# Expert phase: weight loads split into column pieces with a semaphore per expert, and token-row loads moved from the gpsimd queue to the sync queue

A Trainium2 kernel in raw Bass, reviewed for correctness before it was run.

## The reference

~~~python
import numpy as np
import jax
import jax.numpy as jnp
def _softmax(x, axis=-1):
    return jax.nn.softmax(x, axis=axis)
def _gelu(x):
    return jax.nn.gelu(x, approximate=True)
def _silu(x):
    return jax.nn.silu(x)
def _sigmoid(x):
    return jax.nn.sigmoid(x)
def _layernorm(x, axis=-1, eps=1e-05):
    m = jnp.mean(x, axis=axis, keepdims=True)
    v = jnp.var(x, axis=axis, keepdims=True)
    return (x - m) / jnp.sqrt(v + eps)
def _scatter_add(tgt, idx, src, axis=0):
    return tgt.at[idx].add(src)
def _segment_sum(src, seg, n):
    return jax.ops.segment_sum(src, seg, n)
kernel_name = 'mk_flamingo_gated_d1_seqx_r4_f23f47'
def setup_inputs(seed: int=0):
    np.random.seed(seed)
    _w = jnp.asarray
    def _rec_inputs():
        import jax
        import jax.numpy as jnp
        _rk = jax.random.key(seed)
        x = -0.0002928 + 1 * jax.random.normal(jax.random.fold_in(_rk, 1), (32, 112, 256), jnp.float32)
        _lenS = 112 - jax.random.randint(jax.random.fold_in(_rk, 7), (32,), 0, max(1, 112 // 4) + 1, jnp.int32)
        _lenS2 = 375 - jax.random.randint(jax.random.fold_in(_rk, 8), (32,), 0, max(1, 375 // 4) + 1, jnp.int32)
        _ctx_1024P = jax.random.normal(jax.random.fold_in(_rk, 11), (32, 16, 256), jnp.float32)
        _ctx_1024c = jax.random.dirichlet(jax.random.fold_in(_rk, 511), 0.3 * jnp.ones((16,), jnp.float32), (32, 375))
        _ctx_1024t = jnp.einsum('bsk,bkd->bsd', _ctx_1024c, _ctx_1024P)
        _ctx_1024t = _ctx_1024t * jax.lax.rsqrt(jnp.mean(jnp.square(_ctx_1024t)) + 1e-12) * 0.953939
        ctx_1024 = -1.39393e-06 + 0.999914 * (_ctx_1024t + 0.3 * jax.random.normal(jax.random.fold_in(_rk, 611), (32, 375, 256), jnp.float32))
        _g = jax.random.normal(jax.random.fold_in(_rk, 9001), (2, 1), jnp.float32)
        _g = jnp.sign(_g) * jnp.maximum(jnp.abs(_g), 1.0) + (_g == 0) * 1.0
        g_xattn = _g[0]
        g_ffn = _g[1]
        return (x, ctx_1024, g_xattn, g_ffn)
    x, ctx_1024, g_xattn, g_ffn = _rec_inputs()
    def _L0_xattn_setup():
        import jax, jax.numpy as jnp
        import numpy as np
        EMBED_DIM = 256
        NUM_HEADS = 16
        HEAD_DIM = EMBED_DIM // NUM_HEADS
        WINDOW = 128
        B, S_Q, S_K = (2, 512, 512)
        def apply_rope(x):
            Dh = x.shape[-1]
            half = Dh // 2
            pos = jnp.arange(x.shape[2], dtype=jnp.float32)
            inv_freq = 1.0 / 10000.0 ** (jnp.arange(0, half, dtype=jnp.float32) / half)
            ang = pos[:, None] * inv_freq[None, :]
            cos = jnp.cos(ang)[None, None, :, :].astype(x.dtype)
            sin = jnp.sin(ang)[None, None, :, :].astype(x.dtype)
            x1, x2 = (x[..., :half], x[..., half:])
            return jnp.concatenate([x1 * cos - x2 * sin, x1 * sin + x2 * cos], axis=-1)
        key = jax.random.key(seed)
        ks = jax.random.split(key, 11)
        scale = 1.0 / np.sqrt(EMBED_DIM)
        inp = {'query': jax.random.normal(ks[0], (B, S_Q, EMBED_DIM), jnp.float32), 'key': jax.random.normal(ks[1], (B, S_K, EMBED_DIM), jnp.float32), 'value': jax.random.normal(ks[2], (B, S_K, EMBED_DIM), jnp.float32), 'Wq': jax.random.normal(ks[3], (EMBED_DIM, EMBED_DIM), jnp.float32) * scale, 'bq': jnp.zeros((EMBED_DIM,), jnp.float32), 'Wk': jax.random.normal(ks[4], (EMBED_DIM, EMBED_DIM), jnp.float32) * scale, 'bk': jnp.zeros((EMBED_DIM,), jnp.float32), 'Wv': jax.random.normal(ks[5], (EMBED_DIM, EMBED_DIM), jnp.float32) * scale, 'bv': jnp.zeros((EMBED_DIM,), jnp.float32), 'Wo': jax.random.normal(ks[6], (EMBED_DIM, EMBED_DIM), jnp.float32) * scale, 'bo': jnp.zeros((EMBED_DIM,), jnp.float32)}
        return inp
    _L0_xattn_all = _L0_xattn_setup()
    _L0_xattn_in = {k: v for k, v in _L0_xattn_all.items() if k in ('Wq', 'bq', 'Wk', 'bk', 'Wv', 'bv', 'Wo', 'bo')}
    del _L0_xattn_all
    def _L0_ffn_setup():
        import jax, jax.numpy as jnp
        import numpy as np
        E, G, TOPK = (32, 16, 2)
        HID, INTER, A_INTER = (256, 512, 128)
        CAP_FACTOR = 1.25
        SCALE = 0.05
        def _stats(x):
            mean = x.mean(-1, keepdims=True)
            std = jnp.std(x, axis=-1, keepdims=True, ddof=1)
            mn = x.min(-1, keepdims=True)
            mx = x.max(-1, keepdims=True)
            l2 = jnp.linalg.norm(x, axis=-1, keepdims=True)
            sp = (jnp.abs(x) < 1e-06).astype(x.dtype).mean(-1, keepdims=True)
            return jnp.concatenate([mean, std, mn, mx, l2, sp], -1)
        key = jax.random.key(seed)
        ks = jax.random.split(key, 8)
        B, N = (4, 256)
        s = lambda k, shape, sc: jax.random.normal(k, shape, jnp.float32) * sc
        return {'x': jax.random.normal(ks[0], (B, N, HID), jnp.float32), 'r1_w': s(ks[1], (HID // 2, HID + 6), 0.02), 'r1_b': jnp.zeros((HID // 2,), jnp.float32), 'r2_w': s(ks[2], (E, HID // 2), 0.02), 'w_up': s(ks[3], (E, 2 * INTER, HID), 0.02), 'w_down': s(ks[4], (E, HID, INTER), 0.02), 'a_up': s(ks[5], (G, 2 * A_INTER, HID), 0.02), 'a_down': s(ks[6], (G, HID, A_INTER), 0.02)}
    _L0_ffn_all = _L0_ffn_setup()
    _L0_ffn_in = {k: v for k, v in _L0_ffn_all.items() if k in ('r1_w', 'r1_b', 'r2_w', 'w_up', 'w_down', 'a_up', 'a_down')}
    del _L0_ffn_all
    return {'x': x, 'ctx_1024': ctx_1024, 'g_xattn': g_xattn, 'g_ffn': g_ffn, 'L0_xattn_Wq': _L0_xattn_in['Wq'], 'L0_xattn_bq': _L0_xattn_in['bq'], 'L0_xattn_Wk': _L0_xattn_in['Wk'], 'L0_xattn_bk': _L0_xattn_in['bk'], 'L0_xattn_Wv': _L0_xattn_in['Wv'], 'L0_xattn_bv': _L0_xattn_in['bv'], 'L0_xattn_Wo': _L0_xattn_in['Wo'], 'L0_xattn_bo': _L0_xattn_in['bo'], 'L0_ffn_r1_w': _L0_ffn_in['r1_w'], 'L0_ffn_r1_b': _L0_ffn_in['r1_b'], 'L0_ffn_r2_w': _L0_ffn_in['r2_w'], 'L0_ffn_w_up': _L0_ffn_in['w_up'], 'L0_ffn_w_down': _L0_ffn_in['w_down'], 'L0_ffn_a_up': _L0_ffn_in['a_up'], 'L0_ffn_a_down': _L0_ffn_in['a_down']}
def reference(x, ctx_1024, g_xattn, g_ffn, L0_xattn_Wq, L0_xattn_bq, L0_xattn_Wk, L0_xattn_bk, L0_xattn_Wv, L0_xattn_bv, L0_xattn_Wo, L0_xattn_bo, L0_ffn_r1_w, L0_ffn_r1_b, L0_ffn_r2_w, L0_ffn_w_up, L0_ffn_w_down, L0_ffn_a_up, L0_ffn_a_down):
    import jax
    import jax.numpy as jnp
    def _L0_xattn_ref(query, key, value, Wq, bq, Wk, bk, Wv, bv, Wo, bo):
        import jax, jax.numpy as jnp
        import numpy as np
        EMBED_DIM = 256
        NUM_HEADS = 16
        HEAD_DIM = EMBED_DIM // NUM_HEADS
        WINDOW = 128
        B, S_Q, S_K = (2, 512, 512)
        def apply_rope(x):
            Dh = x.shape[-1]
            half = Dh // 2
            pos = jnp.arange(x.shape[2], dtype=jnp.float32)
            inv_freq = 1.0 / 10000.0 ** (jnp.arange(0, half, dtype=jnp.float32) / half)
            ang = pos[:, None] * inv_freq[None, :]
            cos = jnp.cos(ang)[None, None, :, :].astype(x.dtype)
            sin = jnp.sin(ang)[None, None, :, :].astype(x.dtype)
            x1, x2 = (x[..., :half], x[..., half:])
            return jnp.concatenate([x1 * cos - x2 * sin, x1 * sin + x2 * cos], axis=-1)
        Bq, Sq, D = query.shape
        Sk = key.shape[1]
        H, Dh = (NUM_HEADS, HEAD_DIM)
        def proj(x, W, b):
            return (x @ W.T + b).reshape(x.shape[0], x.shape[1], H, Dh).transpose(0, 2, 1, 3)
        q = apply_rope(proj(query, Wq, bq))
        k = apply_rope(proj(key, Wk, bk))
        v = proj(value, Wv, bv)
        q = q * Dh ** (-0.5)
        scores = jnp.einsum('bhqd,bhkd->bhqk', q, k)
        q_idx = jnp.arange(Sq)[:, None]
        kv_idx = jnp.arange(Sk)[None, :]
        rel = kv_idx - q_idx
        mask = (rel > 0) | (rel < -WINDOW)
        mask4 = mask[None, None, :, :]
        neg = jnp.finfo(scores.dtype).min
        scores = jnp.where(mask4, neg, scores)
        probs = jax.nn.softmax(scores, axis=-1)
        all_masked = jnp.all(mask4, axis=-1, keepdims=True)
        probs = jnp.where(all_masked, jnp.zeros((), probs.dtype), probs)
        out = jnp.einsum('bhqk,bhkd->bhqd', probs, v)
        out = out.transpose(0, 2, 1, 3).reshape(Bq, Sq, D)
        return out @ Wo.T + bo
    def _L0_ffn_ref(x, r1_w, r1_b, r2_w, w_up, w_down, a_up, a_down):
        import jax, jax.numpy as jnp
        import numpy as np
        E, G, TOPK = (32, 16, 2)
        HID, INTER, A_INTER = (256, 512, 128)
        CAP_FACTOR = 1.25
        SCALE = 0.05
        def _stats(x):
            mean = x.mean(-1, keepdims=True)
            std = jnp.std(x, axis=-1, keepdims=True, ddof=1)
            mn = x.min(-1, keepdims=True)
            mx = x.max(-1, keepdims=True)
            l2 = jnp.linalg.norm(x, axis=-1, keepdims=True)
            sp = (jnp.abs(x) < 1e-06).astype(x.dtype).mean(-1, keepdims=True)
            return jnp.concatenate([mean, std, mn, mx, l2, sp], -1)
        B, N, C = x.shape
        xf = x.reshape(-1, C)
        T = xf.shape[0]
        cap = int(CAP_FACTOR * T / E)
        ri = jnp.concatenate([xf, _stats(xf)], -1)
        h = jax.nn.gelu(ri @ r1_w.T + r1_b, approximate=False)
        probs = jax.nn.softmax(h @ r2_w.T, -1)
        topp, topi = jax.lax.top_k(probs, TOPK)
        wnorm = topp / topp.sum(-1, keepdims=True)
        eids = jnp.arange(E)
        hit = topi[..., None] == eids
        routed = hit.any(1)
        Wc = jnp.where(hit, wnorm[..., None], 0.0).sum(1)
        score = jnp.where(routed, probs, -jnp.inf)
        idx = jnp.argsort(-score, axis=0)[:cap].T
        valid = jnp.take_along_axis(routed.T, idx, 1)
        w = jnp.take_along_axis(Wc.T, idx, 1) * valid
        xe = xf[idx]
        up = jnp.einsum('eci,eji->ecj', xe, w_up)
        gate, upv = jnp.split(up, 2, axis=-1)
        hact = jax.nn.silu(gate) * upv
        ye = jnp.einsum('ecj,eoj->eco', hact, w_down)
        out = jnp.zeros((T, C), xf.dtype).at[idx.reshape(-1)].add((w[..., None] * ye).reshape(-1, C))
        Wmask = jnp.zeros((T, E), xf.dtype).at[idx, eids[:, None]].add(w)
        gw = SCALE * Wmask.reshape(T, G, E // G).sum(-1)
        aup = jnp.einsum('tc,gjc->tgj', xf, a_up)
        ag, av = jnp.split(aup, 2, axis=-1)
        ah = jax.nn.silu(ag) * av
        ay = jnp.einsum('tgj,goj->tgo', ah, a_down)
        out = out + jnp.einsum('tg,tgo->to', gw, ay)
        return out.reshape(B, N, C)
    x = x + jnp.tanh(g_xattn[0]) * _L0_xattn_ref(_layernorm(x, axis=-1), ctx_1024, ctx_1024, L0_xattn_Wq, L0_xattn_bq, L0_xattn_Wk, L0_xattn_bk, L0_xattn_Wv, L0_xattn_bv, L0_xattn_Wo, L0_xattn_bo)
    x = x + jnp.tanh(g_ffn[0]) * _L0_ffn_ref(_layernorm(x, axis=-1), L0_ffn_r1_w, L0_ffn_r1_b, L0_ffn_r2_w, L0_ffn_w_up, L0_ffn_w_down, L0_ffn_a_up, L0_ffn_a_down)
    return x
_drawn_inputs = setup_inputs
def setup_inputs(seed=0):
    import zlib
    import numpy as np
    out = dict(_drawn_inputs(seed))
    spreads = {'L0_xattn_bq': (0.0, 0.451),
     'L0_xattn_bk': (0.0, 0.8),
     'L0_xattn_bv': (0.0, 0.1),
     'L0_xattn_bo': (0.0, 0.1),
     'L0_ffn_r1_b': (0.0, 0.8)}
    factors = {'L0_ffn_r1_w': 6.894,
     'L0_ffn_r2_w': 6.897,
     'L0_ffn_w_up': 6.885,
     'L0_ffn_w_down': 6.885,
     'L0_ffn_a_up': 8.0,
     'L0_ffn_a_down': 8.0}
    for name, (base, spread) in spreads.items():
        noise = np.random.default_rng([zlib.crc32(name.encode()), seed]).standard_normal(out[name].shape)
        drawn = base * np.exp(spread * noise) if base else spread * noise
        out[name] = jnp.asarray(drawn.astype(out[name].dtype))
    for name, factor in factors.items():
        out[name] = (out[name] * factor).astype(out[name].dtype)
    return out
~~~

## The kernel before

This version passed the check below.

Parts that the change does not touch are left out, as marked.

~~~python
from contextlib import ExitStack
import numpy as np
import concourse.bass as bass
from concourse import mybir
F32 = mybir.dt.float32
BF16 = mybir.dt.bfloat16
I32 = mybir.dt.int32
ALU = mybir.AluOpType
ACT = mybir.ActivationFunctionType
X = mybir.AxisListType.X
NB, T, C = 32, 112, 256
NH, DH = 16, 16
WINDOW = 128
assert T <= WINDOW
GB = 4
NG = NB // GB
NT = GB * T
HU = 4
NU = NH // HU
GU = GB * NU
VE = DH + 1
NE, NGRP, INTER, AINTER = 32, 16, 512, 128
HID = 128
NST = 6
TOKENS = NB * T
CAP = int(1.25 * TOKENS / NE)
HC = CAP // 2
ROW = C + NE + 1
BIG = float(1 << 20)
NCH, CHB = 4, NB // 4
DIGITS, DBITS, ROUNDS, CANDS = 3, 10, 5, 3
WARM = 12
IDLE = {7: 12, 12: 18, 14: 2}
ABOVE = float(2 << DBITS)
KE = INTER // 128
KD = KE + 1
WE_COLS = 2 * 2 * INTER + KE * C
WA_COLS = 2 * 2 * AINTER + C
SCALE = 0.05
TAB = {}
_at = 0
for _name, _n in (("ident", 128), ("cos", T), ("sin", T), ("causal", T), ("lower", T), ("rev", NE),
                  ("slot0", NE), ("parity", 2), ("chunk", 128)):
    TAB[_name] = slice(_at, _at + _n)
    _at += _n
TAB_COLS = _at
# ... lines 47 to 63 left out
def search_table():
    cols = 1 + CANDS
    sign = np.array([1, 1, 1, -1], np.float32)
    steps = [4 ** (ROUNDS - 1 - r) for r in range(ROUNDS)] + [0]
    above = [sign * np.array([0] + [j * s - 0.5 for j in range(1, cols)]) for s in steps]
    t = np.zeros((128, (2 * ROUNDS + 3) * cols), np.float32)
    for r in range(ROUNDS):
        t[:, r * 2 * cols:(r * 2 + 1) * cols] = sign * steps[r]
        t[:, (r * 2 + 1) * cols:(r * 2 + 2) * cols] = above[r + 1]
    t[:, -3 * cols:-2 * cols] = sign + above[0]
    t[:, -2 * cols:-cols] = sign
    t[:, -cols:] = [0, CAP, CAP, 2 * CAP - TOKENS]
    return t
def wait(eng, sem, value):
# ... lines 78 to 99 left out
FRONT = [(0, "K", 0), (2, "K", 1), (3, "V", 0), (5, "X", 0), (6, "X", 1), (7, "Q", 0), (9, "Q", 1), (14, "V", 1)]
OUT = sorted([(NU * b + 8, "A", b) for b in range(GB)] + [(NU * b + 9, "O", b) for b in range(GB)])
ROUTE = [(GU + 10, "T", 0), (GU + 11, "T", 1), (GU + 14, "S", 0), (GU + 15, "H", 0)]
KINDS = (FRONT, OUT, ROUTE)
FIRST = (0, 0, 1)
STEPS = GU
TURN, WEIGH, ATT = 2, 3, 3
ROTATE = (1, 5, 8, 11)
LN1_STATS, LN1_APPLY = 0, 3
LN2_APPLY = 7
XF_STATS = {9: ("mean",), 11: ("zeros0",), 12: ("zeros1",), 13: ("min", "max")}
GELU, GELU_TAIL, SHIFTED = 0, 5, (5, 7)
LOGITS = {1: (0, 1), 2: (2, 3), 6: (4, 5)}
CHOOSE = {9: (0, 1), 10: (2,), 11: (3,), 12: (4, 5), 13: (6,), 14: (7,), 15: (8, 9)}
# ... lines 114 to 129 left out
BS, BT, BO, BM = (0, 1), (2, 3), 4, (5, 6, 7)
POOL_LINKS, DVE_LINKS = 22, 38
# ... lines 132 to 134 left out
def build(nc, d):
    ctx = ExitStack()
    with ctx:
        program(nc, d, ctx)
def program(nc, d, ctx):
    def sb(name, shape, dt=F32):
        return ctx.enter_context(nc.sbuf_tensor(name, shape, dt))
    def sem(name):
        return ctx.enter_context(nc.semaphore(name))
    tab = sb("tab", [128, TAB_COLS])
    ident = tab[:, TAB["ident"]]
    xf_all = sb("xf_all", [T, NB, ROW])
    hpre = sb("hpre", [HID, TOKENS])
    we = [[sb(f"we{s}{j}", [128, WE_COLS]) for j in range(2)] for s in range(2)]
    wa = [sb(f"wa{s}", [128, WA_COLS]) for s in range(2)]
    gates = sb("gates", [128, 4])
    r2t = sb("r2t", [HID, NE])
    banks = [ctx.enter_context(nc.psum_tensor(f"bank{i}", [128, 512], F32)) for i in range(8)]
    ARENA = 25440
# ... lines 154 to 199 left out
    st = take(T, [GB, NST])
    xft = we[1][0][:, 0:2 * NT].rearrange("p (c t) -> p c t", c=2)
    stt = we[1][0][0:NST, 2 * NT:3 * NT]
    pcos = [we[1][1][:, i * NT:(i + 1) * NT] for i in range(2)]
    spj = [we[1][0][0:T, 3 * NT + i * C:3 * NT + (i + 1) * C] for i in range(2)]
    used[0] = 0
    prb, w0, w1, h1, h2 = (take(T, [NB, NE]) for _ in range(5))
    sc = take(T, [CHB, NCH, NE])
    sc_flat = sc.rearrange("p j c e -> p (j c e)")
    col = [take(T, [NB]) for _ in range(8)]
    assert used[0] <= free_early
    w2, w3 = (take(T, [NB, NE]) for _ in range(2))
    se = take(128, [CHB * T])
    F16 = mybir.dt.float16
# ... lines 214 to 224 left out
    thd, thr = take(NE, [NE]), take(T, [NE])
    ge = take(T, [2, NE, NB], BF16)
    inc = take(T, [2, NE, NB], BF16)
    fresh = take(T, [2, NE, NB], BF16)
    lowb, onesb = take(T, [T], BF16), take(T, [T], BF16)
    ones = take(128, [T])
    dest = take(T, [2, NB], I32)
    used[0] = 0
    xr = [take(HC, [2, ROW]) for _ in range(4)]
    xet = [take(128, [2, CAP]) for _ in range(2)]
    th = [take(128, [CAP]) for _ in range(2)]
# ... lines 236 to 258 left out
    s_xft, s_ln2a = sem("xft_ready"), sem("xf_ready")
    s_zeros = sem("zeros_ready")
    s_dve, s_pool = sem("vector_chain"), sem("pool_chain")
    x_rows = d["x"].rearrange("(n p) c -> p n c", p=T)
    o_rows = d["out"][0:TOKENS, :].rearrange("(n p) c -> p n c", p=T)
    block = ctx.enter_context(nc.Block())
    plain = Plain(sem("waits_carried"))
    GV = {}
    for s, per in ((s_mv1, 1), (s_rs1, 1), (s_xn, 1), (s_xb, 1), (s_xnt, 2), (s_proj, 4), (s_rot, 4),
                   (s_rope, 4), (s_kz, 4 * GB), (s_v, 2), (s_s, GU), (s_mx, GU), (s_exp, GU), (s_ptr, GU),
                   (s_pte[0], GU // 2), (s_pte[1], GU // 2), (s_pv, GU), (s_att, GB),
                   (s_attt, GB), (s_x1, GB), (s_ln2, 1), (s_ln2a, 1), (s_mean, 1), (s_rs2, 1), (s_mv3, 1), (s_st, 1),
                   (s_xft, 3), (s_xout, 16), (s_xfc, 16)):
        GV[s] = per * NG
    GV[s_xfc] += 1
    for kind in range(3):
        GV[s_m[kind]] = NG * len(KINDS[kind])
        GV[s_mf[kind]] = FIRST[kind] + NG * len(KINDS[kind])
    def attention_done(eng):
        for s, v in GV.items():
            eng.wait_ge(s, v)
    def groups(eng_fori, body, chain=None, per_trip=0):
        body(-1, 1, True, False, False)
        body(0, 0, True, True, False)
        with eng_fori(0, (NG - 2) // 2) as i:
            if chain:
                chain.enter(i, per_trip)
            body(2 * i + 1, 1, True, True, True, i + 2)
            body(2 * i + 2, 0, True, True, True, i + 2)
            if chain:
                chain.leave((NG - 2) // 2)
        body(NG - 1, 1, False, True, True)
        body(NG, 0, False, False, True)
    def keep_warm(times, weights, data):
        for _ in range(times):
            nc.tensor.matmul(banks[BS[0]][0:T, 0:NT], weights, data, start=True, stop=True)
    w_sem = [sem("experts_in0"), sem("experts_in1")]
    s_xs, s_xr = sem("rows_dispatched"), [sem(f"xr_in{i}") for i in range(4)]
    s_added = sem("rows_added")
    def load_pair(p, slot):
        for j in range(2):
            nc.sync.dma_start(we[slot][j][:], d["w_experts"][2 * p + j]).then_inc(w_sem[slot], 16)
        nc.sync.dma_start(wa[slot][:], d["w_adapters"][p]).then_inc(w_sem[slot], 16)
    s_h, s_lg, s_sub, s_e = sem("gelu_ready"), sem("logits_ready"), sem("logits_shifted"), sem("exp_of_logits")
    s_dig, s_ones, s_scr, s_set = sem("digits_in"), sem("ones_ready"), sem("scores_by_token"), sem("scores_turned")
    s_cnt, s_tot, s_thd, s_thr = sem("chunk_counts"), sem("totals"), sem("thresholds"), sem("thresholds_spread")
    s_ge, s_inc, s_slot, s_dest = sem("compared"), sem("prefix_ready"), sem("slots_counted"), sem("destinations")
    s_cand, s_cmp = sem("candidates"), sem("scores_to_compare")
    s_share = sem("shares_ready")
    EARLY = (NG - 2) * GB
    LATE = slice(EARLY, NB)
    def gelu(g):
        h = hpre[:, g * NT:(g + 1) * NT]
        nc.scalar.activation(h, h, ACT.Gelu).then_inc(s_h, 1)
    def routing_scalar(act):
        def shifted_exp(rows, count):
            act.wait_ge(s_sub, count)
            nc.scalar.activation(w0[:, rows, :], w0[:, rows, :], ACT.Exp).then_inc(s_e, 1)
        attention_done(act)
        gelu(NG - 1)
        shifted_exp(LATE, 3)
        act.wait_ge(s_set, 1)
        nc.scalar.copy(se[:, 0:GB * T], banks[2][:, 0:GB * T])
        nc.scalar.copy(se[:, GB * T:], banks[3][:, 0:GB * T]).then_inc(s_set, 1)
        for k in range(DIGITS):
            with nc.scalar.Fori(0, ROUNDS) as r:
                act.wait_ge(s_cand, (ROUNDS + 1) * k + r + 1)
                nc.scalar.activation(junk[2], live[k], ACT.Sign, bias=cand[:, 3:4],
                                     accum_out=cnt[:, 2:3]).then_inc(s_cnt, 1)
    def logits(pe, rows, bank, start=0):
        for b in range(rows.start, rows.stop):
            pe.wait_ge(s_h, b // GB + 1)
            at = start + (b - rows.start) * NE
            last = nc.tensor.matmul(banks[bank][0:T, at:at + NE], hpre[:, b * T:(b + 1) * T], r2t[:],
                                    start=True, stop=True)
        last.then_inc(s_lg, 1)
    def routing_tensor(pe):
        attention_done(pe)
        logits(pe, LATE, BS[0])
# ... lines 338 to 341 left out
        last.then_inc(s_set, 1)
        with nc.tensor.Fori(0, DIGITS * ROUNDS) as r:
            pe.wait_ge(s_cnt, 2 * r + 2)
            nc.tensor.matmul(banks[4][:, 0:CANDS], tab[:, TAB["chunk"]], cnt, start=True, stop=True).then_inc(s_tot, 1)
        pe.wait_ge(s_thd, 1)
        pe.wait_ge(s_ones, 3)
        nc.tensor.matmul(banks[5][0:T, 0:NE], ones[0:NE], thd, start=True, stop=True).then_inc(s_thr, 1)
        part_of = lambda a, w, q: a[:, w, :, q * 16:(q + 1) * 16].rearrange("p e b -> p b e")
        pe.wait_ge(s_ge, 1)
        for w in range(2):
            for q in range(2):
                nc.tensor.matmul(banks[2 * w + q][0:T, :], lowb, part_of(ge, w, q), start=True, stop=False)
        pe.wait_ge(s_inc, 1)
        for q in range(2):
# ... lines 356 to 358 left out
            nc.tensor.matmul(banks[2 + q][0:T, :], onesb,
                             inc[:, 0, :, NB - 1].unsqueeze(1).to_broadcast([T, 16, NE]),
                             start=False, stop=True).then_inc(s_slot, 1)
    over_b = lambda a, n: a.unsqueeze(1).to_broadcast([T, n, NE])
    over_e = lambda a: a.unsqueeze(2).to_broadcast([T, a.shape[1], NE])
# ... lines 364 to 370 left out
    def choose(dve, link, rows, part, count):
# ... lines 372 to 392 left out
        elif part == 9:
            link(nc.vector.tensor_tensor(v, h1[:, rows, :], h2[:, rows, :], ALU.add))
            for chunk in range(rows.start // CHB, rows.stop // CHB):
                at = slice(chunk * CHB, (chunk + 1) * CHB)
                last = nc.vector.tensor_tensor(sc[:, :, chunk, :], prb[:, at, :], w1[:, at, :], ALU.mult)
            link(last)
# ... lines 399 to 408 left out
    def routing_vector(dve, link):
# ... lines 410 to 418 left out
        dve.wait_ge(s_set, 2)
        cols = 1 + CANDS
        def take_digit(k):
            shift = DBITS * (DIGITS - 1 - k)
# ... lines 423 to 428 left out
        for k in range(DIGITS):
            if k:
# ... lines 431 to 433 left out
                link(nc.vector.tensor_tensor(live[k], live[k], over, ALU.add))
            link(nc.vector.tensor_copy(cand, srt[:, 2 * ROUNDS * cols:(2 * ROUNDS + 1) * cols]))
            dve.sem_inc(s_cand, 1)
            for r in range(ROUNDS):
# ... lines 438 to 441 left out
                dve.sem_inc(s_cnt, 1)
                link(nc.vector.scalar_tensor_tensor(base, srt[:, (2 * ROUNDS + 1) * cols:(2 * ROUNDS + 2) * cols],
                                                    cand[:, 0:1], srt[:, (2 * r + 1) * cols:(2 * r + 2) * cols],
                                                    ALU.mult, ALU.add))
                if k == 0 and r in (0, 1):
# ... lines 447 to 454 left out
                link(nc.vector.scalar_tensor_tensor(reached, banks[4][:, 0:CANDS], 0.0,
                                                    srt[:, (2 * ROUNDS + 2) * cols + 1:(2 * ROUNDS + 3) * cols],
                                                    ALU.add, ALU.is_ge, accum_out=passed))
                link(nc.vector.scalar_tensor_tensor(cand, srt[:, 2 * r * cols:(2 * r + 1) * cols], passed, base,
                                                    ALU.mult, ALU.add))
                dve.sem_inc(s_cand, 1)
# ... lines 461 to 478 left out
        dve.sem_inc(s_ge, 1)
        flat = lambda a: a.rearrange("p w e b -> p (w e b)")
        link(nc.vector.tensor_tensor_scan(flat(inc), flat(fresh), flat(ge), 0.0, ALU.mult, ALU.add))
        dve.sem_inc(s_inc, 1)
        for c in range(NCH):
            rows = slice(c * CHB, (c + 1) * CHB)
            at = slice((c % 2) * CHB * NE, (c % 2 + 1) * CHB * NE)
            pg = banks[c // 2][0:T, at].rearrange("p (b e) -> p b e", e=NE)
            pq = banks[2 + c // 2][0:T, at].rearrange("p (b e) -> p b e", e=NE)
            if c % 2 == 0:
                dve.wait_ge(s_slot, c // 2 + 1)
            gec = [ge[:, w, :, rows].rearrange("p e b -> p b e") for w in range(2)]
            every = lambda a: a.unsqueeze(1).to_broadcast([T, CHB, NE])
            w0c, w1c, w2c = w0[:, rows, :], w1[:, rows, :], w2[:, rows, :]
            nc.vector.tensor_tensor(w0c, gec[0], pg, ALU.mult)
            nc.vector.tensor_tensor(w2c, gec[0], gec[1], ALU.add)
            link(nc.vector.tensor_tensor(w1c, gec[1], pq, ALU.mult))
            link(nc.vector.tensor_tensor(w0c, w0c, w1c, ALU.add))
            link(nc.vector.scalar_tensor_tensor(w1c, w2c, -BIG, w0c, ALU.mult, ALU.add))
            link(nc.vector.tensor_scalar(w2c, w0c, float(CAP), BIG, ALU.is_ge, ALU.mult))
            link(nc.vector.tensor_tensor(w1c, w1c, w2c, ALU.add))
            link(nc.vector.tensor_tensor(w1c, w1c, every(tab[0:T, TAB["slot0"]]), ALU.add))
            nc.vector.tensor_tensor(w0c, w1c, h1[:, rows, :], ALU.mult)
            link(nc.vector.tensor_tensor(w2c, w1c, h2[:, rows, :], ALU.mult))
            nc.vector.tensor_reduce(col[0][:, rows], w0c, X, ALU.add)
            link(nc.vector.tensor_reduce(col[1][:, rows], w2c, X, ALU.add))
            for k in range(2):
                last = nc.vector.tensor_copy(dest[:, k, rows], col[k][:, rows])
            link(last)
            dve.sem_inc(s_dest, 1)
    s_xet, s_xrt, s_up, s_th, s_hh, s_yt, s_yts, s_yw, s_yr = (sem(n) for n in (
        "xet_ready", "rows_turned", "up_done", "tanh_ready", "hidden_ready", "down_done", "yt_ready",
        "y_turned", "y_ready"))
    s_gs = sem("gated")
    LAST = NE - 4
    def experts_sync(sp):
        with nc.sync.Fori(0, NE // 4 - 1) as i:
            for s in range(2):
                sp.wait_ge(s_yt, 4 * i + 2 * s + 2)
                load_pair(2 * i + s + 2, s)
    def experts_pool(pool, link):
        attention_done(pool)
        link(nc.gpsimd.memset(fresh, 1.0))
        link(nc.gpsimd.memset(fresh[:, :, :, 0], 0.0))
        pool.wait_ge(s_set, 1)
        link(nc.gpsimd.tensor_tensor(w2, h1, h2, ALU.add))
        link(nc.gpsimd.tensor_scalar(w2, w2, -1.0, None, ALU.add))
        for chunk in range(NCH):
            link(nc.gpsimd.tensor_tensor(sc[:, :, chunk, :], sc[:, :, chunk, :],
                                         w2[:, chunk * CHB:(chunk + 1) * CHB, :], ALU.add))
        pool.sem_inc(s_cmp, 1)
        pool.wait_ge(s_share, 1)
        link(nc.gpsimd.tensor_tensor(prb, h1, over_e(col[4]), ALU.mult))
        link(nc.gpsimd.tensor_tensor(w3, h2, over_e(col[5]), ALU.mult))
        link(nc.gpsimd.tensor_tensor(xf_all[:, :, C:C + NE], prb, w3, ALU.add))
        pool.wait_ge(s_fo, 16 * (NE + 1))
        slots = d["slots_flat"]
        for b in range(NB):
            if b % CHB == 0:
                pool.wait_ge(s_dest, b // CHB + 1)
            for k in range(2):
                nc.gpsimd.indirect_dma_start(slots, bass.IndirectOffsetOnAxis(ap=dest[:, k, b:b + 1], axis=0),
                                             xf_all[:, b, :], None, bounds_check=NE * CAP - 1,
                                             oob_is_err=False).then_inc(s_xs, 16)
        pool.wait_ge(s_xs, 16 * 2 * NB)
        for e in range(4):
            nc.gpsimd.dma_start(xr[e], d["slots"][e]).then_inc(s_xr[e], 16)
        def expert(e, j, load=True):
            wait(pool, s_added, 32 * e)
            if load:
                plain(pool)
                slot = (j - 1) % 4
                nc.gpsimd.dma_start(xr[slot], d["slots"][e + 3]).then_inc(s_xr[slot], 16)
            pool.wait_ge(s_yr, e + 1)
            plain(pool)
            for h in range(2):
                nc.gpsimd.indirect_dma_start(d["out"], bass.IndirectOffsetOnAxis(
                    ap=xr[j][:, h, ROW - 1:ROW].bitcast(I32), axis=0), yr[j % 2][:, h, :], None,
                    compute_op=ALU.add).then_inc(s_added, 16)
        for j in range(4):
            expert(j, j, j > 0)
        with nc.gpsimd.Fori(1, NE // 4 - 1) as i:
            for j in range(4):
                expert(4 * i + j, j)
        for j in range(4):
            expert(NE - 4 + j, j, j == 0)
        pool.wait_ge(s_added, 32 * NE)
    def experts_scalar(act):
        def rows_turned(e, j):
            act.wait_ge(s_xrt, e + 1)
            nc.scalar.copy(xet[j % 2].rearrange("p c t -> p (c t)"), banks[4][:, 0:2 * CAP]).then_inc(s_xet, 1)
        def expert(e, j, last):
            for k in range(KD):
                n, m = KD * e + k, KD * j + k
                act.wait_ge(s_up, n + 1)
                wait(act, s_gs, n - 1)
                nc.scalar.activation(th[m % 2], banks[m % 4][:, 0:CAP], ACT.Tanh, scale=0.5).then_inc(s_th, 1)
            if not last:
                rows_turned(e + 1, (j + 1) % 4)
            act.wait_ge(s_yt, e + 1)
            wait(act, s_yw, e - 1)
            nc.scalar.copy(yt[j % 2][:, 0, :], banks[5][:, 0:CAP])
            nc.scalar.copy(yt[j % 2][:, 1, :], banks[6][:, 0:CAP]).then_inc(s_yts, 1)
        rows_turned(0, 0)
        for j in range(4):
            expert(j, j, False)
        with nc.scalar.Fori(1, NE // 4 - 1) as i:
            for j in range(4):
                expert(4 * i + j, j, False)
        for j in range(4):
            expert(NE - 4 + j, j, j == 3)
    def experts_vector(dve, link):
        def turned(e, j):
            dve.wait_ge(s_yw, e + 1)
            wait(dve, s_added, 32 * (e - 1))
            for h in range(2):
                last = nc.vector.tensor_scalar(yr[j % 2][:, h, :], banks[7][0:HC, h * C:(h + 1) * C],
                                               xr[j][:, h, bass.ds(C + e, 1)], None, ALU.mult)
            last.then_inc(s_yr, 1)
        def expert(e, j, first):
            for k in range(KD):
                if k == 1 and not first:
# ... lines 601 to 605 left out
                if k == 0:
                    wait(dve, s_yt, e - 1)
                if k < KE:
                    nc.vector.tensor_tensor(hh[j % 2][:, k, :], gs[m % 2], banks[m % 4][:, CAP:2 * CAP],
# ... lines 610 to 614 left out
        for j in range(4):
            expert(j, j, j == 0)
        with nc.vector.Fori(1, NE // 4) as i:
            for j in range(4):
                expert(4 * i + j, j, False)
        turned(NE - 1, 3)
    def experts_tensor(pe):
        def turn_rows(e, j, loads):
            pe.wait_ge(s_xr[j], 16 * loads)
            wait(pe, s_xet, e)
            for c in range(2):
                for h in range(2):
                    last = nc.tensor.transpose(banks[4][:, c * CAP + h * HC:c * CAP + (h + 1) * HC],
                                               xr[j][:, h, c * 128:(c + 1) * 128], ident[0:HC, 0:HC])
            last.then_inc(s_xrt, 1)
        def up(e, j, k):
            n, m = KD * e + k, KD * j + k
            wait(pe, s_hh, n - 3)
            w, width, at = (we[j // 2][j % 2], INTER, k * 128) if k < KE else (wa[j // 2], AINTER, 0)
            for part in range(2):
                for c in range(2):
                    col0 = c * 2 * width + part * width + at
                    last = nc.tensor.matmul(banks[m % 4][:, part * CAP:(part + 1) * CAP], w[:, col0:col0 + 128],
                                            xet[j % 2][:, c, :], start=(c == 0), stop=(c == 1))
            last.then_inc(s_up, 1)
        def down(e, j, k):
            pe.wait_ge(s_hh, KD * e + k + 1)
            if k == 0:
                wait(pe, s_yts, e)
            w, col0 = (we[j // 2][j % 2], 4 * INTER + k * C) if k < KE else (wa[j // 2], 4 * AINTER)
            for o in range(2):
                last = nc.tensor.matmul(banks[5 + o][:, 0:CAP], w[:, col0 + o * 128:col0 + (o + 1) * 128],
                                        hh[j % 2][:, k, :], start=(k == 0), stop=(k == KD - 1))
            if k == KD - 1:
                last.then_inc(s_yt, 1)
        def turn_back(e, j):
            pe.wait_ge(s_yts, e + 1)
            wait(pe, s_yr, e)
            for h in range(2):
                for o in range(2):
                    last = nc.tensor.transpose(banks[7][0:HC, h * C + o * 128:h * C + (o + 1) * 128],
                                               yt[j % 2][:, o, h * HC:(h + 1) * HC], ident)
            last.then_inc(s_yw, 1)
        def four(i, loads, first, last_four):
            for j in range(4):
                e = 4 * i + j
                if j % 2 == 0:
                    pe.wait_ge(w_sem[j // 2], 48 * loads)
                pe.wait_ge(s_xet, e + 1)
                for k in range(KD):
                    up(e, j, k)
                    if k == 0 and not (first and j == 0):
                        turn_back(e - 1, (j - 1) % 4)
                    if k >= 2:
                        down(e, j, k - 2)
                if j < 3:
                    turn_rows(e + 1, j + 1, loads)
                elif not last_four:
                    turn_rows(e + 1, 0, loads + 1)
                down(e, j, KD - 2)
                down(e, j, KD - 1)
        pe.wait_ge(s_xs, 16 * 2 * NB)
        keep_warm(WARM // 4, ident[0:T, 0:T], tab[0:T, 0:NT])
        turn_rows(0, 0, 1)
        four(0, 1, True, False)
        with nc.tensor.Fori(1, NE // 4 - 1) as i:
            four(i, i + 1, False, False)
        four(NE // 4 - 1, NE // 4, False, True)
        turn_back(NE - 1, 3)
    @block.sync
    def _(sp):
        nc.sync.dma_start(ctxt[0], d["ctx"][0]).then_inc(s_ctx[0], 16)
        nc.sync.dma_start(wk, d["wk"]).then_inc(s_first, 16)
        nc.sync.dma_start(gates[:, 0:2], d["gates"].partition_broadcast(128)).then_inc(s_gl, 16)
        nc.sync.dma_start(bqk, d["bqk"]).then_inc(s_first, 16)
        nc.sync.dma_start(xin, x_rows[:, 0:GB, :]).then_inc(s_xin, 16)
        nc.sync.dma_start(tab[:], d["table"]).then_inc(s_tab, 16)
        nc.sync.dma_start(gbo, d["bo"].partition_broadcast(T)).then_inc(s_first, 16)
        nc.sync.dma_start(bvb, d["bv"].partition_broadcast(T)).then_inc(s_const, 16)
        for dst, name in ((wv, "wv"), (wq, "wq"), (wo, "wo"), (r1t, "r1t"), (r1s, "r1s"), (r1b, "r1b"),
                          (r2t[:], "r2t")):
            nc.sync.dma_start(dst, d[name]).then_inc(s_const, 16)
        def fill_slots():
            sp.wait_ge(s_filled, 2)
            with nc.sync.Fori(0, NE) as e:
                nc.sync.dma_start(d["slots"][e], fill).then_inc(s_fo, 16)
            nc.sync.dma_start(d["out"][TOKENS:TOKENS + CAP, :].rearrange("(s p) c -> p s c", p=HC),
                              zero).then_inc(s_fo, 16)
        def group(g, par, front, own, prev, _=1):
            if front and own:
                wait(sp, s_v, 2 * g)
                plain(sp)
                wait(sp, s_proj, 4 * g)
                plain(sp)
                nc.sync.dma_start(ctxt[1 - par], d["ctx"][g + 1]).then_inc(s_ctx[1 - par], 16)
                wait(sp, s_xn, g + 1)
                plain(sp)
                wait(sp, s_xb, g + 1)
                plain(sp)
                nc.sync.dma_start(xin, x_rows[:, bass.ds(GB * (g + 1), GB), :]).then_inc(s_xin, 16)
                if not prev:
                    fill_slots()
                    load_pair(0, 0)
            if prev:
                wait(sp, s_x1, GB * g)
                plain(sp)
                nc.sync.dma_start(o_rows[:, bass.ds(GB * (g - 1), GB), :], x1[1 - par]).then_inc(s_xout, 16)
            if prev:
                wait(sp, s_ln2a, g)
                plain(sp)
                nc.sync.dma_start(xf_all[:, bass.ds(GB * (g - 1), GB), 0:C], xf).then_inc(s_xfc, 16)
        sp.sem_inc(s_xfc, 1)
        groups(nc.sync.Fori, group)
        attention_done(sp)
        load_pair(1, 1)
        nc.sync.dma_start(srt, d["search"]).then_inc(s_dig, 16)
        experts_sync(sp)
    @block.gpsimd
    def _(pool):
        link = Chain(pool, s_pool)
        link(nc.gpsimd.memset(hpre[0:HC, 0:2 * ROW + 2 * C], 0.0))
        nc.gpsimd.iota(fill[:, :, ROW - 1].bitcast(I32), pattern=[[HC, 2]], base=TOKENS,
                       channel_multiplier=1).then_inc(s_filled, 1)
        nc.gpsimd.iota(xf_all[:, :, ROW - 1].bitcast(I32), pattern=[[T, NB]], base=0,
                       channel_multiplier=1).then_inc(s_filled, 1)
        nc.gpsimd.memset(half_pow[:, 0:4], -0.5)
        link(nc.gpsimd.memset(half_pow[:, 4:8], 0.5))
        def ln1_rstd(n):
            wait(pool, s_mv1, n + 1)
            plain(pool)
            link(nc.gpsimd.tensor_scalar(tmp4, mv1[:, :, 1], 1e-5, None, ALU.add))
            signal(pool, nc.gpsimd.tensor_tensor(rs1, tmp4, half_pow[:, 0:4], ALU.pow), s_rs1, n + 1)
# ... lines 747 to 765 left out
        def spread(n, par, b):
# ... lines 767 to 769 left out
            for r in range(4):
                rows = slice(32 * r, 32 * r + 32)
                signal(pool, nc.gpsimd.tensor_tensor(
                    kz[b % 2][rows, :, 2 * r:2 * r + 2, :],
# ... lines 774 to 776 left out
        def ln2_rstd(r):
            wait(pool, s_ln2, r + 1)
            plain(pool)
            link(nc.gpsimd.tensor_scalar(tmp4, mv2[:, :, 1], 1e-5, None, ALU.add))
            signal(pool, nc.gpsimd.tensor_tensor(rs2, tmp4, half_pow[:, 0:4], ALU.pow), s_rs2, r + 1)
        def router_stats(r):
            wait(pool, s_mean, r + 1)
            plain(pool)
            link(nc.gpsimd.tensor_scalar(tmp4, mv3[:, :, 1], float(C) / (C - 1), None, ALU.mult))
            link(nc.gpsimd.tensor_tensor(st[:, :, 1], tmp4, half_pow[:, 4:8], ALU.pow))
            link(nc.gpsimd.tensor_tensor(tmp4, mv3[:, :, 0], mv3[:, :, 0], ALU.mult))
            link(nc.gpsimd.tensor_tensor(tmp4, tmp4, mv3[:, :, 1], ALU.add), plain)
            link(nc.gpsimd.tensor_scalar(tmp4, tmp4, float(C), None, ALU.mult))
            signal(pool, nc.gpsimd.tensor_tensor(st[:, :, 4], tmp4, half_pow[:, 4:8], ALU.pow), s_st, r + 1)
# ... lines 791 to 818 left out
        pool.wait_ge(s_tab, 16)
        groups(nc.gpsimd.Fori, group, link, POOL_LINKS)
        experts_pool(pool, link)
    @block.scalar
    def _(act):
# ... lines 824 to 861 left out
        def group(g, par, front, own, prev, _=1):
            for s in range(STEPS):
# ... lines 864 to 886 left out
                if not own and not front and s == GELU_TAIL:
                    act.wait_ge(s_mf[2], FIRST[2] + len(ROUTE) * (NG - 1))
                    gelu(NG - 2)
        groups(nc.scalar.Fori, group)
        routing_scalar(act)
        experts_scalar(act)
    @block.vector
    def _(dve):
# ... lines 895 to 906 left out
        def ln1_stats(n):
            wait(dve, s_xin, 16 * (n + 1))
            wait(dve, s_xn, n)
            for b in range(GB):
                last = nc.vector.bn_stats(bns[:, b, :], xin[:, b, :])
            link(last, plain)
            for b in range(GB):
                last = nc.vector.bn_aggr(mv1[:, b, :], bns[:, b, :])
# ... lines 915 to 923 left out
        def rotate(n, z):
            wait(dve, s_proj, 4 * n + z + 1)
            wait(dve, s_rope, 4 * n + z - 1)
            plain(dve)
            nc.vector.stream_shuffle(prot[z % 2], proj[z % 2],
                                     mask=[i + DH // 2 if i % DH < DH // 2 else i - DH // 2 for i in range(32)])
# ... lines 930 to 943 left out
        def residual(q, par, b, kind, n):
# ... lines 945 to 950 left out
            if b == GB - 2:
                for i in range(GB - 1):
                    last = nc.vector.bn_stats(bns[:, i, :], x1[par][:, i, :])
                link(last, plain)
                for i in range(GB - 1):
                    last = nc.vector.bn_aggr(mv2[:, i, :], bns[:, i, :])
                link(last)
            if b == GB - 1:
                link(nc.vector.bn_stats(bns[:, b, :], x1[par][:, b, :]), plain)
                link(nc.vector.bn_aggr(mv2[:, b, :], bns[:, b, :]))
                dve.sem_inc(s_ln2, 1)
# ... lines 962 to 968 left out
        def xf_stats(r, part):
            if part == "mean":
                for b in range(GB):
                    last = nc.vector.bn_stats(bns[:, b, :], xf[:, b, :])
                link(last, plain)
                for b in range(GB):
                    last = nc.vector.bn_aggr(mv3[:, b, :], bns[:, b, :])
# ... lines 976 to 994 left out
        def group(g, par, front, own, prev, _=1):
            for s in range(STEPS):
# ... lines 997 to 1004 left out
                if own:
                    wait(dve, s_s, GU * g + s + 1)
                    nc.vector.tensor_reduce(nmx[s % 2], banks[BS[s % 2]][0:T, 0:HU * T].rearrange(
                        "p (h k) -> p h k", h=HU), X, ALU.max, negate=True).then_inc(s_mx, 1)
                for back, u in unit_at(s, TURN, own, prev):
                    if u % 2 == 0:
# ... lines 1011 to 1029 left out
                if own and not front:
                    if s == SHIFTED[0]:
                        for done, value in ((s_v, 2 * NG), (s_proj, 4 * NG), (s_rope, 4 * NG), (s_xb, NG),
                                            (s_xnt, 2 * NG), (s_kz, 4 * (GB * g + 1)), (s_s, GU * g)):
                            dve.wait_ge(done, value)
                    for h, rows in enumerate((slice(0, 16), slice(16, EARLY))):
                        if s == SHIFTED[h]:
                            shift_logits(dve, link, rows, BM[0], rows.stop // GB)
                    for part in CHOOSE.get(s, ()):
                        choose(dve, link, slice(0, EARLY), part, 1)
        groups(nc.vector.Fori, group, link, DVE_LINKS)
        routing_vector(dve, link)
        experts_vector(dve, link)
    @block.tensor
    def _(pe):
        def item(q, par, loads, kind, what, j, n):
            out = banks[BM[kind]]
            wait(pe, s_mf[kind], FIRST[kind] + len(KINDS[kind]) * q + n)
# ... lines 1048 to 1057 left out
            elif what in "KQ":
                if what == "K":
                    pe.wait_ge(s_ctx[par], 16 * loads)
                else:
                    wait(pe, s_xnt, 2 * (q + 1))
# ... lines 1063 to 1076 left out
            elif what == "V":
                pe.wait_ge(s_ctx[par], 16 * loads)
                for h in range(2):
                    for c in range(2):
# ... lines 1081 to 1094 left out
        def scores(g, par, s):
# ... lines 1096 to 1103 left out
            nc.tensor.matmul(out, qt[par][:, t, b * T:(b + 1) * T], kz[b % 2][:, t, h:h + HU, :],
                             start=False, stop=True).then_inc(s_s, 1)
        def turn(q, u):
            wait(pe, s_exp, GU * q + u + 1)
# ... lines 1108 to 1112 left out
        def weigh(q, par, u):
# ... lines 1114 to 1123 left out
            last.then_inc(s_pv, 1)
        def group(g, par, front, own, prev, loads=1):
            for s in range(STEPS):
                for back, u in unit_at(s, TURN, own, prev):
# ... lines 1128 to 1156 left out
def kernel(**inputs):
# ... lines 1158 to 1184 left out
    d = {n[:-3]: nc.dram_tensor(n, v.shape, mybir.dt.from_np(v.dtype), kind="ExternalInput").ap()
         for n, v in arrays.items()}
    d["out"] = nc.dram_tensor("rows_out", (TOKENS + CAP, C), F32, kind="ExternalOutput").ap()
    slots = nc.dram_tensor("slots", (NE * CAP, ROW), F32).ap()
# ... lines 1189 to 1194 left out
~~~

## The change

Each expert's weights are fetched as six 512-column DMAs on a semaphore of their own, and adapters get separate semaphores. An expert's buffer can then be refilled as soon as that expert's down projection is done, and the tensor engine waits only for what it is about to use. The loads of dispatched token rows move from the gpsimd queue to the sync queue, into the same refill sequence. In the expert phase the gpsimd queue is left with the accumulating scatters, written as four static calls plus one plain loop over the other experts.

~~~diff
--- before.py
+++ after.py
@@ -291,15 +291,24 @@
         body(NG, 0, False, False, True)
     def keep_warm(times, weights, data):
         for _ in range(times):
             nc.tensor.matmul(banks[BS[0]][0:T, 0:NT], weights, data, start=True, stop=True)
-    w_sem = [sem("experts_in0"), sem("experts_in1")]
+    PIECE = 512
+    PIECES = WE_COLS // PIECE
+    w_sem = [sem(f"expert_in{i}") for i in range(4)]
+    a_sem = [sem("adapter_in0"), sem("adapter_in1")]
     s_xs, s_xr = sem("rows_dispatched"), [sem(f"xr_in{i}") for i in range(4)]
     s_added = sem("rows_added")
+    def load_expert(e, j):
+        for i in range(PIECES):
+            cols = slice(i * PIECE, (i + 1) * PIECE)
+            nc.sync.dma_start(we[j // 2][j % 2][:, cols], d["w_experts"][e][:, cols]).then_inc(w_sem[j], 16)
+    def load_adapter(p, slot):
+        nc.sync.dma_start(wa[slot][:], d["w_adapters"][p]).then_inc(a_sem[slot], 16)
     def load_pair(p, slot):
-        for j in range(2):
-            nc.sync.dma_start(we[slot][j][:], d["w_experts"][2 * p + j]).then_inc(w_sem[slot], 16)
-        nc.sync.dma_start(wa[slot][:], d["w_adapters"][p]).then_inc(w_sem[slot], 16)
+        load_expert(2 * p, 2 * slot)
+        load_adapter(p, slot)
+        load_expert(2 * p + 1, 2 * slot + 1)
     s_h, s_lg, s_sub, s_e = sem("gelu_ready"), sem("logits_ready"), sem("logits_shifted"), sem("exp_of_logits")
     s_dig, s_ones, s_scr, s_set = sem("digits_in"), sem("ones_ready"), sem("scores_by_token"), sem("scores_turned")
     s_cnt, s_tot, s_thd, s_thr = sem("chunk_counts"), sem("totals"), sem("thresholds"), sem("thresholds_spread")
     s_ge, s_inc, s_slot, s_dest = sem("compared"), sem("prefix_ready"), sem("slots_counted"), sem("destinations")
@@ -511,12 +520,22 @@
         "y_turned", "y_ready"))
     s_gs = sem("gated")
     LAST = NE - 4
     def experts_sync(sp):
+        def refill(e, p, j):
+            sp.wait_ge(s_yt, e + 1)
+            load_expert(e + 4, j)
+            if j % 2 == 1:
+                load_adapter(p + 2, j // 2)
+            sp.wait_ge(s_added, 32 * (e + 1))
+            plain(sp)
+            nc.sync.dma_start(xr[j], d["slots"][e + 4]).then_inc(s_xr[j], 16)
+        sp.wait_ge(s_xs, 16 * 2 * NB)
+        for e in range(4):
+            nc.sync.dma_start(xr[e], d["slots"][e]).then_inc(s_xr[e], 16)
         with nc.sync.Fori(0, NE // 4 - 1) as i:
-            for s in range(2):
-                sp.wait_ge(s_yt, 4 * i + 2 * s + 2)
-                load_pair(2 * i + s + 2, s)
+            for j in range(4):
+                refill(4 * i + j, 2 * i + j // 2, j)
     def experts_pool(pool, link):
         attention_done(pool)
         link(nc.gpsimd.memset(fresh, 1.0))
         link(nc.gpsimd.memset(fresh[:, :, :, 0], 0.0))
@@ -539,30 +558,22 @@
             for k in range(2):
                 nc.gpsimd.indirect_dma_start(slots, bass.IndirectOffsetOnAxis(ap=dest[:, k, b:b + 1], axis=0),
                                              xf_all[:, b, :], None, bounds_check=NE * CAP - 1,
                                              oob_is_err=False).then_inc(s_xs, 16)
-        pool.wait_ge(s_xs, 16 * 2 * NB)
-        for e in range(4):
-            nc.gpsimd.dma_start(xr[e], d["slots"][e]).then_inc(s_xr[e], 16)
-        def expert(e, j, load=True):
+        def expert(e, j):
+            pool.wait_ge(s_yr, e + 1)
+            plain(pool)
             wait(pool, s_added, 32 * e)
-            if load:
-                plain(pool)
-                slot = (j - 1) % 4
-                nc.gpsimd.dma_start(xr[slot], d["slots"][e + 3]).then_inc(s_xr[slot], 16)
-            pool.wait_ge(s_yr, e + 1)
             plain(pool)
             for h in range(2):
                 nc.gpsimd.indirect_dma_start(d["out"], bass.IndirectOffsetOnAxis(
                     ap=xr[j][:, h, ROW - 1:ROW].bitcast(I32), axis=0), yr[j % 2][:, h, :], None,
                     compute_op=ALU.add).then_inc(s_added, 16)
         for j in range(4):
-            expert(j, j, j > 0)
-        with nc.gpsimd.Fori(1, NE // 4 - 1) as i:
+            expert(j, j)
+        with nc.gpsimd.Fori(1, NE // 4) as i:
             for j in range(4):
                 expert(4 * i + j, j)
-        for j in range(4):
-            expert(NE - 4 + j, j, j == 0)
         pool.wait_ge(s_added, 32 * NE)
     def experts_scalar(act):
         def rows_turned(e, j):
             act.wait_ge(s_xrt, e + 1)
@@ -657,10 +668,11 @@
             last.then_inc(s_yw, 1)
         def four(i, loads, first, last_four):
             for j in range(4):
                 e = 4 * i + j
+                pe.wait_ge(w_sem[j], 16 * PIECES * loads)
                 if j % 2 == 0:
-                    pe.wait_ge(w_sem[j // 2], 48 * loads)
+                    pe.wait_ge(a_sem[j // 2], 16 * loads)
                 pe.wait_ge(s_xet, e + 1)
                 for k in range(KD):
                     up(e, j, k)
                     if k == 0 and not (first and j == 0):
~~~

## The check

The check is the build for the chip, then a run in the instruction-level simulator with its race detector on. The run must end, and the outputs must be finite and agree with the reference within bounds. The ways it can end:

A. it passes
B. a data race: two accesses to the same memory (SBUF, PSUM or DRAM) that nothing orders, a PSUM bank conflict among them
C. a semaphore race: a wait that different increments can meet, or an increment or clear that is not ordered with a wait and can change what the wait sees
D. deadlock or hang: instructions wait on each other for ever, whether the build finds the cycle, the simulator stops, or the run times out
E. NaN or inf turns up in an output or on the way
F. wrong values: finite, but they differ from the reference by more than the check allows
G. a read of memory that was never written or still holds another tile's data, or an access out of bounds
H. the build refuses the kernel: no space, an operand or instruction that the hardware rules do not allow, or a check of the builder such as low-precision accumulation
I. the chip stops the program with an error

## The review, before the run

**Piece arithmetic.** `WE_COLS` is 2·2·512 + 4·256 = 3072, so `PIECES = WE_COLS // PIECE` is exactly 6 and no tail columns are left unloaded. Each load adds 96 to `w_sem[j]`. The wait `16 * PIECES * loads` asks for 96, 192, up to 768, so a partial arrival cannot satisfy it.

**Weight buffers `we`.** The writer is `load_expert`; the readers are `up` and `down` on the tensor engine.
- The refill follows `sp.wait_ge(s_yt, e + 1)`. `s_yt` is incremented by the last matmul of `down(e, j, KD - 1)`, after every read of that buffer in PE order.
- That same PE stream has already passed its `w_sem[j]` wait, so increments of two rounds never mix.
- Slot mapping agrees: `load_pair(p, slot)` uses j = 2·slot and 2·slot+1, and `we[j // 2][j % 2]` is what PE reads.
- The `we[1]` scratch views are protected as before, because `load_pair(1, 1)` stays after `attention_done(sp)`.

**Adapters `wa`.** Adapter p serves experts 2p and 2p+1. The refill happens only at odd j, after that expert's `s_yt`. PE waits on `a_sem` at even j for `16 * loads`. The counts match over 8 rounds.

**Indices.** The loop has i = 0..6. The highest expert is 4·6+3+4 = 31 and the highest adapter is 2·6+1+2 = 15. With the preloads, each `w_sem`, `a_sem` and `s_xr` receives 8 rounds.

**Row buffers `xr`.** There are three readers: PE transposes, the vector engine's share column in `turned`, and the index column of the gpsimd scatter.
- The refill waits for `s_added >= 32 * (e + 1)`. The scatter of e follows `s_yr >= e + 1`, so the vector reads are covered. `s_yt` covers the transposes.
- Gpsimd still waits for `32 * e` before issuing expert e. Expert e+1 therefore cannot contribute to the 32·(e+1) that sync awaits.
- Gpsimd never waits on `s_xr` itself. Its index read follows the load through `s_xr`, `s_xrt`, `s_xet`, the matmuls, `s_yw` and `s_yr`.

**First row loads.** `xr` overlays routing scratch, and the DRAM slots are written by 64 scatters. Sync waits for `16 * 2 * NB` = 1024, hence every scatter. Those were issued after `s_dest`, `s_fo` and the gpsimd chain, so the scratch users and the slot filling come earlier. Dropping gpsimd's own `s_xs` wait loses nothing, since its next step needs `s_yr`.

**Deadlock.** The doubtful order is sync blocking on `s_added` of e before it refills e+1.
- That scatter needs `turn_back(e)`, which PE runs inside expert e+1, after `up(e+1, ·, 0)`.
- Expert e+1's weights and rows came from refill e−3 or from the preload, so the dependency always points back four experts.
- The swapped waits in the gpsimd `expert` are also safe: `turned(e)` needs only `s_added >= 32 * (e - 1)`, which is finished by expert e−2.
- The gpsimd loop `Fori(1, NE // 4)` plus four static calls covers all 32 experts. The final wait of `32 * NE` is reachable.

**DMA rules.** The row load is fp32 to fp32 without accumulate, so HWDGE may carry it. Sync already wrote `d["slots"][e]` in `fill_slots`. The Trainium skill's "DMA: Bandwidth & Descriptors" warns against one semaphore shared by transfers in flight when a wait can be met early. Here every wait takes the complete batch. Four more semaphores fit.

**Numerics and PSUM.** No arithmetic, bank assignment or matmul grouping changes.

**Least trust.** The place is `d["w_experts"][e][:, cols]` inside the sync loop: a static slice on an access pattern that already has a register offset, now 24 such DMAs per trip. If the builder handled this poorly or ran short of registers, the build would refuse it. The old loop already used a register-indexed `w_experts`, and the other engines' loops hold dozens of register expressions, so this is a small risk.

Chances: A 88%, B 3%, C 2%, D 2%, E 0.5%, F 1%, G 0.5%, H 2.5%, I 0.5%.

Forecast: A

## The result

The version passed the check. It also gave the right result on a Trainium2 chip.

## Which parts matter

Each of these was run through the same check:

- the change without its part at lines 515 to 518 (from `with nc.sync.Fori(0, NE // 4 - 1) as i:`) of the kernel before: deadlocked ("DeadlockException: Deadlock detected! / simulate(): machine quiescent with 28 timeline(s) still parked — deadlock: /   core 0 I-1242: parked on SemWait { wait: SyncWait { sync_type: semaphore, id: 189, ant_name: Some("y_ready"), wait_mode: sem_ge_imm, wait_value: Some(1), wait_reg: None }, receive_overhead_ns: 8 }")
- the change without its part at lines 543 to 552 (from `pool.wait_ge(s_xs, 16 * 2 * NB)`) of the kernel before: was refused by the build ("IndexError: For AP AP { tensor: Py(0x7fc86db27240), offset: Int(0), ap: BoxedI64Pairs([[40460, 32], [289, 70], [20230, 2], [1, 289]]), const_val: None, runtime_checks: RuntimeChecks(None), dep_tracking_offset: None }, index RuntimeValue(val=BinaryOp(left=RuntimeValue(val=BinaryOp(left=RuntimeValue(val=RegisterHandles(handles=(RegisterHandle(name="Pool_Pool_experts_pool_fori_1334_i_snap_1337", engine=Pool),)), min_val=1, max_val=7, guaranteed_mod_val=0, out_of_modulus=1), right=RuntimeValue(val=4, min_val=4, max_val=4, guaranteed_mod_val=0, out_of_modulus")

## Why

The version passed, and two runs with a part left out show which pieces depend on each other.

**Handing over the row loads.** After the change, the only loads of `xr` are in `experts_sync`. With the part at lines 515 to 518 left out, the run deadlocked, and one parked wait is on `y_ready` for 1.
- In code order, the tensor engine comes first, in `turn_rows(0, 0, 1)`, at `pe.wait_ge(s_xr[j], 16 * loads)`.
- The vector engine's `turned` and gpsimd's `pool.wait_ge(s_yr, e + 1)` for e = 0 come later in the chain.
- With no row loads on sync and the gpsimd row loads already gone, nothing increments `s_xr`. No expert finishes, so `s_yr` never reaches 1.

The message names one of 28 parked timelines. That the tensor engine's `s_xr` wait is the root is read from the code.

**Handing over the loop shape.** The old gpsimd code loads `d["slots"][e + 3]`, so it needed the last four experts peeled off. With lines 543 to 552 kept old, `Fori(1, NE // 4)` lets i reach 7. Then e + 3 = 4·7 + 1 + 3 = 32 already at j = 1, past the 32 entries. The build refused it with an `IndexError` whose register has `max_val=7`. The new `expert` loads nothing, so it can run to e = 31. In `experts_sync` the loop stops at i = 6, and `e + 4` is at most 31.

**Reuse of `xr`.** `sp.wait_ge(s_added, 32 * (e + 1))` precedes the load of e + 4 into `xr[j]`. Scatter e follows `s_yr`, so the vector engine's read of the share column is done. `s_yt` covers the transposes. The count is unambiguous because gpsimd waits for `32 * e` before it issues scatter e. Waiting for only `32 * e` would let the load overwrite the index column that scatter e still reads (not run).

**No cycle through sync.** Sync holds up the row load of e + 4, and every later refill, until scatter e completes. Scatter e needs `turn_back(e)`, which the tensor engine issues inside expert e + 1. That expert's rows and `we` weights came from the refill after expert e − 3 or from the preload. Its adapter came from that refill, from the one after expert e − 2 when e + 1 is even, or from the preload. All of these are earlier on sync.

**Weights.** 3072 / 512 gives exactly 6 pieces, so `16 * PIECES * loads` is met only when all six have landed. Each `we` buffer is refilled only after `s_yt` has counted its last `down`. A `PIECE` that does not divide 3072 would leave the tail columns unloaded (not run).

**Adapters.** They are refilled only at odd j, after the second expert that uses them. Refilling at even j could overwrite an adapter that the next expert still reads (not run).

**Not settled.** No run isolates a single wait in `refill`, the split into pieces, the separate semaphores or the swapped waits in the gpsimd `expert`; the second run put the old order of those waits back, but together with the old loads, and the build refused it. Their safety rests on the counts above and on the pass. Whether the change is faster is not shown.

## On a chip

The simulator shows one timing, and the Trainium skill's "DMA: Bandwidth & Descriptors" says that DMAs on one queue need not complete in order, so the order on a chip rests on the waits for full counts in the code. The version also gave the right result on a Trainium2 chip, which supports those waits but does not show every possible timing.

## The review in hindsight

The forecast of A was right. The deciding step was tracing the new sync wait back to its source: "Expert e+1's weights and rows came from refill e−3 or from the preload, so the dependency always points back four experts." Together with the ordering found for `s_added` and the full-batch counts for `w_sem`, this closed the serious suspicions with lines of code. The quoted sentence passes over the adapter of an even expert, which comes from refill e−2, three experts back; that is still earlier on sync, so the conclusion holds.

Its place of least trust was the column slice `d["w_experts"][e][:, cols]`, as a possible refusal by the build. The full change built, so that worry was unfounded. The build did refuse one partial version over an index, but that was the old `d["slots"][e + 3]` under the longer gpsimd loop.

The review checked the largest index on sync, 31, and noted that the new gpsimd loop covers all 32 experts. It did not remark that the longer loop became legal only because the look-ahead load had left it. That is a gap in explanation, not an error.

## What to carry to other kernels

When loads move from one queue to another, check that every load of each buffer, the first ones included, is still issued and not issued twice: with the old loads gone and the new ones left out, the run here deadlocked. When a loop with a look-ahead index is merged or lengthened, work out the largest index at the last trip, because here the build refused one past the end. When one transfer is split into several, check that the pieces cover the whole and that each wait asks for the full sum, since the Trainium skill's "DMA: Bandwidth & Descriptors" says a partial count does not tell which bytes have landed.
